# Routing-gate logits: two token halves on separate PSUM partition groups, a narrower copy to SBUF, and the transposes that follow

A Trainium2 kernel in raw Bass, reviewed for correctness before it was run.

## The reference

~~~python
import numpy as np
import jax
import jax.numpy as jnp
def _softmax(x, axis=-1):
    return jax.nn.softmax(x, axis=axis)
def _gelu(x):
    return jax.nn.gelu(x, approximate=True)
def _silu(x):
    return jax.nn.silu(x)
def _sigmoid(x):
    return jax.nn.sigmoid(x)
def _layernorm(x, axis=-1, eps=1e-05):
    m = jnp.mean(x, axis=axis, keepdims=True)
    v = jnp.var(x, axis=axis, keepdims=True)
    return (x - m) / jnp.sqrt(v + eps)
def _scatter_add(tgt, idx, src, axis=0):
    return tgt.at[idx].add(src)
def _segment_sum(src, seg, n):
    return jax.ops.segment_sum(src, seg, n)
kernel_name = 'mk_conv_preact_d2_conv_nchw1024_r4_b82f04'
def setup_inputs(seed: int=0):
    np.random.seed(seed)
    _w = jnp.asarray
    def _rec_inputs():
        import jax
        import jax.numpy as jnp
        _gk = jax.random.key(seed)
        x = -7.109e-06 + 0.09999 * jax.random.normal(jax.random.fold_in(_gk, 1), (16, 256, 16, 16), jnp.float32)
        return x
    x = _rec_inputs()
    def _L0_conv_setup():
        import jax, jax.numpy as jnp
        import numpy as np
        B, N, Fh, T, K, C = (16, 256, 16, 16, 3, 16)
        def _col_softmax(S):
            return jax.nn.softmax(S, axis=1)
        key = jax.random.key(seed)
        ks = jax.random.split(key, 16)
        rn = lambda k, shape, s: jax.random.normal(k, shape, dtype=jnp.float32) * s
        x = rn(ks[0], (B, N, Fh, T), 0.1)
        cheb = rn(ks[1], (K, N, N), 1.0 / np.sqrt(N))
        Theta = rn(ks[2], (K, Fh, C), (2.0 / (Fh + C)) ** 0.5)
        W1 = rn(ks[3], (T,), T ** (-0.5))
        W2 = rn(ks[4], (Fh, T), (2.0 / (Fh + T)) ** 0.5)
        W3 = rn(ks[5], (Fh,), Fh ** (-0.5))
        b_s = jnp.zeros((1, N, N), jnp.float32)
        V_s = rn(ks[6], (N, N), N ** (-0.5))
        U1 = rn(ks[7], (N,), N ** (-0.5))
        U2 = rn(ks[8], (Fh, N), (2.0 / (Fh + N)) ** 0.5)
        U3 = rn(ks[9], (Fh,), Fh ** (-0.5))
        b_e = jnp.zeros((1, T, T), jnp.float32)
        V_e = rn(ks[10], (T, T), T ** (-0.5))
        tw = rn(ks[11], (C, C, 1, 3), (2.0 / (C * 3)) ** 0.5)
        tb = jnp.zeros((C,), jnp.float32)
        rw = rn(ks[12], (C, Fh), (2.0 / Fh) ** 0.5)
        rb = jnp.zeros((C,), jnp.float32)
        gamma = jnp.ones((C,), jnp.float32)
        beta = jnp.zeros((C,), jnp.float32)
        return dict(x=x, cheb=cheb, Theta=Theta, W1=W1, W2=W2, W3=W3, b_s=b_s, V_s=V_s, U1=U1, U2=U2, U3=U3, b_e=b_e, V_e=V_e, tw=tw, tb=tb, rw=rw, rb=rb, gamma=gamma, beta=beta)
    _L0_conv_all = _L0_conv_setup()
    _L0_conv_in = {k: v for k, v in _L0_conv_all.items() if k in ('cheb', 'Theta', 'W1', 'W2', 'W3', 'b_s', 'V_s', 'U1', 'U2', 'U3', 'b_e', 'V_e', 'tw', 'tb', 'rw', 'rb', 'gamma', 'beta')}
    del _L0_conv_all
    def _L1_conv_setup():
        import jax, jax.numpy as jnp
        import numpy as np
        B, C, H, W = (2, 256, 16, 16)
        E, TOP_K = (8, 2)
        FFN = C
        key = jax.random.key(seed)
        ks = jax.random.split(key, 5)
        s = 0.02
        return {'hidden_states': jax.random.normal(ks[0], (B, C, H, W), jnp.float32), 'gate_w': jax.random.normal(ks[1], (E, C), jnp.float32) * s, 'w1': jax.random.normal(ks[2], (E, FFN, C), jnp.float32) * s, 'w2': jax.random.normal(ks[3], (E, C, FFN), jnp.float32) * s, 'w3': jax.random.normal(ks[4], (E, FFN, C), jnp.float32) * s}
    _L1_conv_all = _L1_conv_setup()
    _L1_conv_in = {k: v for k, v in _L1_conv_all.items() if k in ('gate_w', 'w1', 'w2', 'w3')}
    del _L1_conv_all
    return {'x': x, 'L0_conv_cheb': _L0_conv_in['cheb'], 'L0_conv_Theta': _L0_conv_in['Theta'], 'L0_conv_W1': _L0_conv_in['W1'], 'L0_conv_W2': _L0_conv_in['W2'], 'L0_conv_W3': _L0_conv_in['W3'], 'L0_conv_b_s': _L0_conv_in['b_s'], 'L0_conv_V_s': _L0_conv_in['V_s'], 'L0_conv_U1': _L0_conv_in['U1'], 'L0_conv_U2': _L0_conv_in['U2'], 'L0_conv_U3': _L0_conv_in['U3'], 'L0_conv_b_e': _L0_conv_in['b_e'], 'L0_conv_V_e': _L0_conv_in['V_e'], 'L0_conv_tw': _L0_conv_in['tw'], 'L0_conv_tb': _L0_conv_in['tb'], 'L0_conv_rw': _L0_conv_in['rw'], 'L0_conv_rb': _L0_conv_in['rb'], 'L0_conv_gamma': _L0_conv_in['gamma'], 'L0_conv_beta': _L0_conv_in['beta'], 'L1_conv_gate_w': _L1_conv_in['gate_w'], 'L1_conv_w1': _L1_conv_in['w1'], 'L1_conv_w2': _L1_conv_in['w2'], 'L1_conv_w3': _L1_conv_in['w3']}
def reference(x, L0_conv_cheb, L0_conv_Theta, L0_conv_W1, L0_conv_W2, L0_conv_W3, L0_conv_b_s, L0_conv_V_s, L0_conv_U1, L0_conv_U2, L0_conv_U3, L0_conv_b_e, L0_conv_V_e, L0_conv_tw, L0_conv_tb, L0_conv_rw, L0_conv_rb, L0_conv_gamma, L0_conv_beta, L1_conv_gate_w, L1_conv_w1, L1_conv_w2, L1_conv_w3):
    import jax
    import jax.numpy as jnp
    def _L0_conv_ref(x, cheb, Theta, W1, W2, W3, b_s, V_s, U1, U2, U3, b_e, V_e, tw, tb, rw, rb, gamma, beta):
        import jax, jax.numpy as jnp
        import numpy as np
        B, N, Fh, T, K, C = (16, 256, 16, 16, 3, 16)
        def _col_softmax(S):
            return jax.nn.softmax(S, axis=1)
        lhs = jnp.einsum('bnft,n->btf', x, U1) @ U2
        rhs = jnp.einsum('f,bnft->bnt', U3, x)
        prod = jnp.einsum('btn,bns->bts', lhs, rhs)
        E = jnp.einsum('kj,bij->bik', V_e, jax.nn.sigmoid(prod + b_e))
        E = _col_softmax(E)
        x_tat = jnp.einsum('bnfj,bjt->bnft', x, E)
        lhs2 = jnp.einsum('bnft,t->bnf', x_tat, W1) @ W2
        rhs2 = jnp.einsum('f,bnft->btn', W3, x_tat)
        prod2 = jnp.einsum('bnt,btm->bnm', lhs2, rhs2)
        S = jnp.einsum('kj,bij->bik', V_s, jax.nn.sigmoid(prod2 + b_s))
        S = _col_softmax(S)
        out = jnp.zeros((B, N, C, T), x.dtype)
        for k in range(cheb.shape[0]):
            r = jnp.einsum('mn,bmn,bmft->bnft', cheb[k], S, x)
            out = out + jnp.einsum('bnft,fo->bnot', r, Theta[k])
        sg = jax.nn.relu(out)
        tc = jax.lax.conv_general_dilated(sg.transpose(0, 2, 1, 3), tw, (1, 1), ((0, 0), (1, 1)), dimension_numbers=('NCHW', 'OIHW', 'NCHW'))
        tc = (tc + tb[None, :, None, None]).transpose(0, 2, 1, 3)
        res = jnp.einsum('bnft,of->bnot', x, rw) + rb[None, None, :, None]
        y = jax.nn.relu(res + tc)
        mu = jnp.mean(y, axis=-1, keepdims=True)
        var = jnp.var(y, axis=-1, keepdims=True)
        return (y - mu) / jnp.sqrt(var + 1e-05) * gamma + beta
    def _L1_conv_ref(hidden_states, gate_w, w1, w2, w3):
        import jax, jax.numpy as jnp
        import numpy as np
        B, C, H, W = (2, 256, 16, 16)
        E, TOP_K = (8, 2)
        FFN = C
        b, c = (hidden_states.shape[0], hidden_states.shape[1])
        space = hidden_states.shape[2:]
        x = jnp.transpose(hidden_states, (0, 2, 3, 1)).reshape(-1, c)
        logits = x @ gate_w.T
        probs = jax.nn.softmax(logits.astype(jnp.float32), axis=-1)
        rw, sel = jax.lax.top_k(probs, TOP_K)
        rw = rw / jnp.sum(rw, axis=-1, keepdims=True)
        rw = rw.astype(x.dtype)
        combine = jnp.sum(jax.nn.one_hot(sel, E, dtype=x.dtype) * rw[..., None], axis=1)
        out = jnp.zeros_like(x)
        for e in range(E):
            h = jax.nn.gelu(x @ w1[e].T, approximate=False) * (x @ w3[e].T)
            out = out + combine[:, e:e + 1] * (h @ w2[e].T)
        out = out.reshape(b, *space, c)
        return jnp.transpose(out, (0, 3, 1, 2))
    def _gn(v, G=32, eps=1e-05):
        B_, C_, H_, W_ = v.shape
        g = v.reshape(B_, G, C_ // G, H_, W_)
        m = jnp.mean(g, axis=(2, 3, 4), keepdims=True)
        s = jnp.var(g, axis=(2, 3, 4), keepdims=True)
        return ((g - m) / jnp.sqrt(s + eps)).reshape(v.shape)
    def _ln_c(v, eps=1e-06):
        m = jnp.mean(v, axis=1, keepdims=True)
        s = jnp.var(v, axis=1, keepdims=True)
        return (v - m) / jnp.sqrt(s + eps)
    def _ln_t(v, eps=1e-05):
        m = jnp.mean(v, axis=-1, keepdims=True)
        s = jnp.var(v, axis=-1, keepdims=True)
        return (v - m) / jnp.sqrt(s + eps)
    def _to_tokens(v):
        B_, C_, H_, W_ = v.shape
        return v.reshape(B_, C_, H_ * W_).transpose(0, 2, 1)
    def _from_tokens(t, like):
        B_, C_, H_, W_ = like.shape
        return t.transpose(0, 2, 1).reshape(B_, C_, H_, W_)
    x = x + _L0_conv_ref(_gn(x), L0_conv_cheb, L0_conv_Theta, L0_conv_W1, L0_conv_W2, L0_conv_W3, L0_conv_b_s, L0_conv_V_s, L0_conv_U1, L0_conv_U2, L0_conv_U3, L0_conv_b_e, L0_conv_V_e, L0_conv_tw, L0_conv_tb, L0_conv_rw, L0_conv_rb, L0_conv_gamma, L0_conv_beta)
    x = x + _L1_conv_ref(_gn(x), L1_conv_gate_w, L1_conv_w1, L1_conv_w2, L1_conv_w3)
    return x
_drawn_inputs = setup_inputs
def setup_inputs(seed=0):
    import zlib
    import numpy as np
    out = dict(_drawn_inputs(seed))
    spreads = {'L0_conv_b_s': (0.0, 0.8),
     'L0_conv_b_e': (0.0, 0.8),
     'L0_conv_tb': (0.0, 0.1),
     'L0_conv_rb': (0.0, 0.1),
     'L0_conv_gamma': (1.0, 0.2),
     'L0_conv_beta': (0.0, 0.1)}
    factors = {'L0_conv_cheb': 8.0,
     'L0_conv_Theta': 8.0,
     'L0_conv_W1': 8.0,
     'L0_conv_W2': 8.0,
     'L0_conv_W3': 8.0,
     'L0_conv_V_s': 8.0,
     'L0_conv_U1': 8.0,
     'L0_conv_U2': 8.0,
     'L0_conv_U3': 8.0,
     'L0_conv_V_e': 8.0,
     'L0_conv_tw': 8.0,
     'L1_conv_gate_w': 4.551,
     'L1_conv_w1': 4.073,
     'L1_conv_w2': 3.937,
     'L1_conv_w3': 3.953}
    for name, (base, spread) in spreads.items():
        noise = np.random.default_rng([zlib.crc32(name.encode()), seed]).standard_normal(out[name].shape)
        drawn = base * np.exp(spread * noise) if base else spread * noise
        out[name] = jnp.asarray(drawn.astype(out[name].dtype))
    for name, factor in factors.items():
        out[name] = (out[name] * factor).astype(out[name].dtype)
    return out
~~~

## The kernel before

This version passed the check below.

Parts that the change does not touch are left out, as marked.

~~~python
from contextlib import ExitStack
import concourse.bass as bass
from concourse import mybir
F32 = mybir.dt.float32
I32 = mybir.dt.int32
BF16 = mybir.dt.bfloat16
ALU = mybir.AluOpType
ACT = mybir.ActivationFunctionType
AX = mybir.AxisListType.X
P = 128
B, N, F, T = 16, 256, 16, 16
C = N // P
FT = F * T
TH = P // F
H = FT // P
K = 3
BAND = (TH + 1) * F
GB = 8
GROUPS = B // GB
LOADS = 4
PAIRS = GB // 2
E = 8
TT = FT // P
TOKENS = B * FT
CAP = TOKENS + P
ROW = N + 2
TILES = 2 * TOKENS // P + E
EPS = 1e-5
BITS = E.bit_length() - 1
AHEAD = 7
RUN = 2 * TOKENS // P + E - 1
SLOTS = 4
START = 2
ID, TRI, ONE, GRP = 0, P, 2 * P, 3 * P
BLK = 4 * P
DSC = BLK + TH + 4
EBASE = DSC + E
TIDX = EBASE + E
PCOL = TIDX + TILES + AHEAD
REP = PCOL + 1
NCONST = REP + FT
SIZES = dict(theta=K * 16, rw=16, tw=3 * 16, w2=T, w3=1, tb=16, rb=16, gamma=T, beta=T,
             u3=F, uu=C * 48, gate=C * E, vet=T, bet=T, w1=1)
COL, NSMALL = {}, 0
for _name, _size in SIZES.items():
    COL[_name] = NSMALL
    NSMALL += _size
NV = C * 16 + C
MAGIC = 1597463007.0
# ... lines 50 to 81 left out
def build(nc, x, consts, small, cheb, vst, bst, w13t, w2t, xrows, yrows, out):
    with ExitStack() as ctx:
        def sb(name, shape, dt=F32):
            return ctx.enter_context(nc.sbuf_tensor(name, [P] + shape, dt))
        def sem(name):
            return ctx.enter_context(nc.semaphore(name))
        bank = [ctx.enter_context(nc.psum_tensor(f"bank{i}", [P, 512], F32)) for i in range(8)]
        cst = sb("cst", [NCONST])
        sml = sb("sml", [NSMALL])
        xs = sb("xs", [B, C, FT])
        xT = sb("xT", [B, H, N])
        xTb = sb("xTb", [2, H, N])
# ... lines 94 to 98 left out
        w2 = sb("w2", [E, C, N])
        thetabd = sb("thetabd", [K, TH, 16])
        rwbd = sb("rwbd", [TH, 16])
        convm = sb("convm", [H, BAND])
        convt = sb("convt", [2, BAND])
        negb = sb("negb", [16])
        tri = sb("tri", [P], BF16)
        one = sb("one", [P], BF16)
        vq = sb("vq", [5, NV])
        vr = sb("vr", [NV])
        i16w1 = sb("i16w1", [T + 1])
        zs, As, xs1 = 2 * C * K * H * P, 2 * C * K * N, GB * C * FT
        work = sb("work", [zs + As + 2 * C * FT])
        z = work[:, 0:zs].rearrange("p (b c k h n) -> p b c k h n", b=2, c=C, k=K, h=H)
        A = work[:, zs:zs + As].rearrange("p (b c k n) -> p b c k n", b=2, c=C, k=K)
        y = work[:, zs + As:].rearrange("p (b c n) -> p b c n", b=2, c=C)
        xn = work[:, 0:xs1].rearrange("p (b c n) -> p b c n", b=GB, c=C)
        uq = work[:, xs1:xs1 + GB * FT].rearrange("p (j f) -> p j f", f=F)
        st6 = sb("st6", [GB * C, 6])
        mv = sb("mv", [GB * C, 2])
        gd = sb("gd", [4, GB * C])
        gr = sb("gr", [2, GB * C])
        ca = sb("ca", [2, GB, T])
        ej = sb("ej", [GB, T + 1])
        eb = sb("eb", [3, GB, T])
        es = sb("es", [4, GB])
        mk = sb("mk", [F])
        gh = sb("gh", [B, H, 48])
        lr = sb("lr", [2, 2 * N])
        sg = sb("sg", [2, C, N])
        nmx = sb("nmx", [2, 2, C])
        es2 = sb("es2", [2, 2, C])
        pe_ = sb("pe_", [C, N])
        pn = sb("pn", [C, N])
        sgT = sb("sgT", [H, N])
        sq = sb("sq", [C, FT])
        s1 = sb("s1", [C, 16])
        yg = sb("yg", [C, FT])
        st62 = sb("st62", [C, 6])
        mv2 = sb("mv2", [C, 2])
        gd2 = sb("gd2", [4, C])
        gr2 = sb("gr2", [2, C])
        xn2 = sb("xn2", [C, FT])
        xtok = sb("xtok", [2, TT, ROW])
        tok = sb("tok", [TT])
        lgT = sb("lgT", [FT])
        mb = sb("mb", [TT, E], BF16)
        rt = sb("rt", [12, TT, E])
        r2 = sb("r2", [10, TT])
        wts = sb("wts", [B, 2, TT])
        cnt = sb("cnt", [E])
        slotf = sb("slotf", [2, TT])
        slot = sb("slot", [2, 2, TT], I32)
        ci = sb("ci", [2, E], I32)
        nt = sb("nt", [3, E])
        NT = TILES + AHEAD
        ge = work[:, 0:2 * NT * E].rearrange("p (a t e) -> p a t e", a=2, t=NT)
        pk = work[:, 2 * NT * E:2 * NT * E + 5 * NT].rearrange("p (a t) -> p a t", a=5)
        tb3 = sb("tb3", [5, NT])
        itab = sb("itab", [2, NT], I32)
        filli = sb("filli", [E], I32)
        fillf = sb("fillf", [E])
        fill = sb("fill", [ROW])
        dest = sb("dest", [4, 1], I32)
        room = xT[:].rearrange("p b h n -> p (b h n)")
        used = [0]
        def over_xT(*shape):
            size = 1
            for d in shape:
                size *= d
            a = room[:, used[0]:used[0] + size]
            used[0] += size
            names = " ".join("abcd"[:len(shape)])
            return a.rearrange(f"p ({names}) -> p {names}", **dict(zip(names.split(), shape)))
        xt = over_xT(SLOTS, ROW)
        xc = over_xT(2, C, P)
        gl = over_xT(2, C, P)
        hh = over_xT(2, C, P)
        hT = over_xT(2, C, P)
        yo = over_xT(4, N)
        dn = over_xT(2, 4, 1)
        used[0] = 0
        yy = over_xT(4, 2, TT, N)
        ym = over_xT(4, TT, N)
        ys = over_xT(2, TT, N)
        oo = over_xT(2, C, FT)
        ld_c = sem("ld_c"); ld_w = sem("ld_w"); ld_m = sem("ld_m")
        ld_x = [sem(f"ld_x{i}") for i in range(LOADS)]
        wkp = sem("wkp"); consts_ready = sem("consts_ready"); zeros_ready = sem("zeros_ready")
        a_v = sem("a_v"); a_hv = sem("a_hv"); a_w = sem("a_w")
        a_stat = sem("a_stat"); a_mean = sem("a_mean"); a_q = sem("a_q"); a_var = sem("a_var"); a_nb = sem("a_nb")
# ... lines 190 to 193 left out
        names = ("b_gh b_lr b_pr b_bs b_th b_L b_max b_exp b_rec b_pn b_tr b_A b_z b_zc b_main b_relu b_conv "
                 "b_y b_cen b_sq b_var b_dn b_x1 b_st b_g1 b_q b_g2 b_nb b_xn b_tk b_tkc b_gt b_gtc b_lg "
                 "b_sh b_ex b_M b_pf b_slot b_sc b_gb b_xb").split()
        s = {n: sem(n) for n in names}
# ... lines 198 to 206 left out
        d_o = sem("d_o"); d_st = [sem("d_st0"), sem("d_st1")]
        cs = lambda a, n: cst[:, a:a + n]
        sm = lambda name: sml[:, COL[name]:COL[name] + SIZES[name]]
        ident = cs(ID, P)
        blk = cs(BLK + 2, TH)
        x_v = x.rearrange("b (c p) f t -> p b c (f t)", p=P)
        out_v = out.rearrange("b (c p) f t -> p b c (f t)", p=P)
        y_v = yrows[0:2 * TOKENS, :].rearrange("(w b k p) n -> p w b k n", w=2, b=B, k=TT)
        def fill_behind(eng, experts):
            for e in experts:
# ... lines 217 to 220 left out
        def _(sp):
            sp.dma_start(cst[:], consts).then_inc(ld_c, 16)
            sp.dma_start(sml[:], small).then_inc(ld_c, 16)
            n = B // LOADS
# ... lines 225 to 237 left out
            for q in range(2):
                sp.wait_ge(sc_done[q], 16 * 2 * TT * (B // 2))
            def load_tile(t, q):
                r = sp.value_load(itab[0:1, 1, bass.ds(t, 1)], min_val=0, max_val=E * CAP)
# ... lines 242 to 271 left out
            landed(3, B // 4)
        @block.tensor
        def _(pe):
            mm = nc.tensor.matmul
            for n in "b_gh b_pr b_L b_tr b_z b_main b_conv b_g1 b_g2 b_tk b_gt b_lg b_pf".split():
                pe.sem_inc(s[n], START)
# ... lines 278 to 280 left out
            def norm_mean(g):
                pe.wait_ge(a_stat, g + 1)
                mm(bank[0][:, 0:GB * C], cs(GRP, P), mv[:, :, 0], start=True, stop=True).then_inc(a_mean, 1)
            def norm_var(g):
                pe.wait_ge(a_q, g + 1)
                mm(bank[0][:, 0:GB * C], cs(GRP, P), gd[:, 2], start=True, stop=True).then_inc(a_var, 1)
            def turn_x(g, j):
                pe.wait_ge(a_xnv, GB * g + (j + 1))
                pe.wait_ge(a_xna, GB * g + (j + 1))
                pe.wait_ge(a_xT, GB * g + (j + 1))
                for h in range(H):
                    for c in range(C):
                        last = nc.tensor.transpose(bank[1 + j % 2][:, (h * C + c) * P:(h * C + c + 1) * P],
                                                   xn[:, j, c, h * P:(h + 1) * P], ident)
                last.then_inc(a_tr, 1)
            def through_u(g, jj):
# ... lines 297 to 299 left out
                for c in range(C):
                    last = mm(bank[3 + jj % 2][0:48, :], sm("uu")[:, c * 48:(c + 1) * 48], xn[:, 2 * jj:2 * jj + 2, c],
                              start=(c == 0), stop=(c == C - 1))
                last.then_inc(a_uq, 1)
# ... lines 304 to 307 left out
            def temporal_product(g):
# ... lines 309 to 311 left out
                for j in range(GB):
                    last = mm(bank[5][0:T, j * T:(j + 1) * T], ca[0:T, 0, j], ca[0:T, 1, j], start=True, stop=True)
                last.then_inc(a_pr, 1)
            def temporal_logits(g):
                pe.wait_ge(a_th, g + 1)
                pe.nop(nofuse=True)
                mm(bank[5][0:T, 0:GB * T], sml[0:T, COL["vet"]:COL["vet"] + T],
                   eb[0:T, 1].rearrange("p b t -> p (b t)"), start=True, stop=True).then_inc(a_er, 1)
            def turn_attention(g):
                pe.wait_ge(a_et, g + 1)
                pe.nop(nofuse=True)
                for j in range(GB):
                    last = mm(bank[6][0:T, j * (T + 1):(j + 1) * (T + 1)], eb[0:T, 0, j], i16w1[0:T, :],
                              start=True, stop=True)
                last.then_inc(a_ej, 1)
            def spread(g):
                pe.wait_ge(a_ec, g + 1)
                for h in range(H):
                    last = mm(bank[7][:, h * GB * (T + 1):(h + 1) * GB * (T + 1)],
                              cst[0:T, REP + h * P:REP + (h + 1) * P], ej[0:T].rearrange("p b t -> p (b t)"),
                              start=True, stop=True)
                last.then_inc(a_rep, 1)
# ... lines 334 to 353 left out
            def mix(b, p):
# ... lines 355 to 358 left out
                for h in range(H):
                    last = mm(bank[0][0:48, 0:N], ghb[:, p, h], xT[:, b, h], start=(h == 0), stop=(h == H - 1))
                last.then_inc(s["b_gh"], 1)
            def product(b, p):
                pe.wait_ge(s["b_lr"], done(b))
                pe.wait_ge(s["b_exp"], done(b - 1))
                for c in range(C):
                    last = mm(bank[1][:, c * N:(c + 1) * N], lr[0:T, p, N + c * P:N + (c + 1) * P],
                              lr[0:T, p, 0:N], start=True, stop=True)
                last.then_inc(s["b_pr"], 1)
            def logits(b, p):
                pe.wait_ge(s["b_th"], done(b))
                for c in range(C):
                    for j in range(C):
                        last = mm(bank[1][:, c * N:(c + 1) * N], vs[:, j, c * P:(c + 1) * P], sg[:, p, j],
                                  start=(j == 0), stop=(j == C - 1))
                last.then_inc(s["b_L"], 1)
            def turn_softmax(b, p):
# ... lines 377 to 380 left out
                for m in range(C):
                    for n in range(C):
                        last = nc.tensor.transpose(bank[3][:, m * N + n * P:m * N + (n + 1) * P],
                                                   pn[:, n, m * P:(m + 1) * P], ident)
                last.then_inc(s["b_tr"], 1)
            def features(b, p, c):
                pe.wait_ge(s["b_xb"], done(b))
                for h in range(H):
                    pe.wait_ge(s["b_zc"], (b * 4 + (c * H + h)) + (START - 1))
                    mm(bank[4 + h][:, 0:K * P], xTb[:, p, h, c * P:(c + 1) * P],
                       thetabd[:].rearrange("p k t o -> p (k t o)"), start=True, stop=True).then_inc(s["b_z"], 1)
            def graph(b, p, h, c):
                if h == 0 and c == 0:
                    pe.wait_ge(s["b_A"], done(b))
                    pe.wait_ge(s["b_zc"], (b * 4 + 4) + START)
                    pe.wait_ge(s["b_relu"], done(b - 1))
                for k in range(K):
                    last = mm(bank[6][:, h * N:(h + 1) * N], z[:, p, c, k, h], A[:, p, c, k],
                              start=(c == 0 and k == 0), stop=(c == C - 1 and k == K - 1))
                if h == H - 1 and c == C - 1:
                    last.then_inc(s["b_main"], 1)
            def conv(b, p):
                pe.wait_ge(s["b_relu"], done(b))
                pe.wait_ge(s["b_y"], done(b - 1))
                for c in range(C):
                    o = bank[7][:, c * FT:(c + 1) * FT]
                    for h in range(H):
                        mm(o[:, h * P:(h + 1) * P], xTb[:, p, h, c * P:(c + 1) * P],
                           rwbd[:].rearrange("p t o -> p (t o)"), start=(c == 0 and h == 0), stop=False,
                           skip_group_check=True)
                    for h in range(H):
                        a = h * (FT - BAND)
                        last = mm(o[:, a:a + BAND], sgT[:, h, c * P:(c + 1) * P], convm[:, h],
                                  start=False, stop=(c == C - 1 and h == H - 1), skip_group_check=True)
                last.then_inc(s["b_conv"], 1)
            def gn_mean(b, p):
                pe.wait_ge(s["b_st"], done(b))
                pe.wait_ge(s["b_slot"], done(b - 2))
                mm(bank[2][:, 0:C], cs(GRP, P), mv2[:, :, 0], start=True, stop=True).then_inc(s["b_g1"], 1)
            def gn_var(b, p):
                pe.wait_ge(s["b_q"], done(b))
                mm(bank[2][:, 0:C], cs(GRP, P), gd2[:, 2], start=True, stop=True).then_inc(s["b_g2"], 1)
            def tokens(b, p):
                pe.wait_ge(s["b_xn"], done(b))
                pe.wait_ge(s["b_lr"], done(min(b + 4, B - 1) if isinstance(b, int) else b + 4))
                pe.wait_ge(s["b_A"], done(min(b + 3, B - 1) if isinstance(b, int) else b + 3))
                for c in range(C):
                    last = mm(bank[3][0:E, 0:FT], sm("gate")[:, c * E:(c + 1) * E], xn2[:, c], start=(c == 0),
                              stop=(c == C - 1))
                last.then_inc(s["b_gt"], 1)
                for k in range(TT):
                    for c in range(C):
                        last = nc.tensor.transpose(bank[0][:, k * N + c * P:k * N + (c + 1) * P],
                                                   xn2[:, c, k * P:(k + 1) * P], ident)
                last.then_inc(s["b_tk"], 1)
            def turn_logits(b, p):
                pe.wait_ge(s["b_gtc"], done(b))
                pe.nop(nofuse=True)
                for k in range(TT):
                    last = nc.tensor.transpose(bank[3][:, FT + k * E:FT + (k + 1) * E], lgT[0:E, k * P:(k + 1) * P],
                                               cst[0:E, ID:ID + E])
                last.then_inc(s["b_lg"], 1)
            def prefix(b, p):
                pe.wait_ge(s["b_nb"], done(min(b + 1, B - 1) if isinstance(b, int) else b + 1))
                pe.wait_ge(s["b_M"], done(b))
                mm(bank[2][:, 64:64 + E], tri[:], mb[:, 0], start=True, stop=True)
                mm(bank[2][:, 72:72 + E], tri[:], mb[:, 1], start=True, stop=False)
                mm(bank[2][:, 72:72 + E], one[:], mb[:, 0], start=False, stop=True)
                mm(bank[2][:, 80:80 + E], one[:], mb[:, 0], start=True, stop=False)
                mm(bank[2][:, 80:80 + E], one[:], mb[:, 1], start=False, stop=True).then_inc(s["b_pf"], 1)
            def turn(i, q, ahead2, ahead1, now, back1, back2, back3):
                if ahead1:
                    logits(i + 1, 1 - q)
                if now:
                    graph(i, q, 0, 0)
                    graph(i, q, 0, 1)
                if ahead2:
                    mix(i + 2, q)
                if back2:
                    gn_mean(i - 2, q)
                if now:
                    graph(i, q, 1, 0)
                if ahead1:
                    turn_softmax(i + 1, 1 - q)
                if back2:
                    gn_var(i - 2, q)
                if now:
                    graph(i, q, 1, 1)
                if ahead1:
                    features(i + 1, 1 - q, 0)
                if ahead2:
                    product(i + 2, q)
                if now:
                    conv(i, q)
                if ahead1:
                    features(i + 1, 1 - q, 1)
                if back3:
                    prefix(i - 3, 1 - q)
                if back2:
                    tokens(i - 2, q)
                if back2:
                    turn_logits(i - 2, q)
            pe.wait_ge(consts_ready, 1)
            pe.wait_ge(ld_w, 48)
            pe.wait_ge(a_gh, GROUPS)
            schedule(pe, turn)
            pe.wait_ge(ld_m, 32)
            pe.wait_ge(tables, 1)
            def transpose_rows(t, k, turns):
                pe.wait_ge(c_ld[k % SLOTS], 16 * (turns + 1))
                pe.wait_ge(c_xc, t + START - 1)
                for c in range(C):
                    last = nc.tensor.transpose(bank[k % 2][:, c * P:(c + 1) * P],
                                               xt[:, k % SLOTS, c * P:(c + 1) * P], ident)
                last.then_inc(c_tr, 1)
# ... lines 496 to 498 left out
            def up(t, q, e):
                pe.wait_ge(c_xc, t + (1 + START))
                pe.wait_ge(c_h, t + START - 1)
                for c in range(C):
                    last = mm(bank[2 + q][:, :], xc[:, q, c], w13[:, e, c].rearrange("p w n -> p (w n)"),
                              start=(c == 0), stop=(c == C - 1))
                last.then_inc(c_up, 1)
            def turn_hidden(t, q):
                pe.wait_ge(c_h, t + (1 + START))
                pe.wait_ge(c_hc, t + START - 1)
                for f in range(C):
                    last = nc.tensor.transpose(bank[6 + q][:, f * P:(f + 1) * P], hh[:, q, f], ident)
                last.then_inc(c_ht, 1)
            def down(t, q, e):
                pe.wait_ge(c_hc, t + (1 + START))
                pe.wait_ge(c_y, t + START - 1)
                for f in range(C):
                    last = mm(bank[4 + q][:, 0:N], hT[:, q, f], w2[:, e, f], start=(f == 0), stop=(f == C - 1))
                last.then_inc(c_dn, 1)
            e = experts(0)
# ... lines 519 to 539 left out
            with pe.Fori(0, B // 2) as i:
                for q in range(2):
# ... lines 542 to 544 left out
                    for c in range(C):
                        for k in range(TT):
                            last = nc.tensor.transpose(bank[6 + q][:, c * FT + k * P:c * FT + (k + 1) * P],
                                                       ys[:, q, k, c * P:(c + 1) * P], ident)
                    last.then_inc(d_tr, 1)
        @block.scalar
        def _(act):
            for n in "b_lr b_th b_exp b_relu b_sq b_xn b_ex b_zc b_xb b_tkc b_gtc b_pn".split():
                act.sem_inc(s[n], START)
            act.sem_inc(a_xT, START)
            nc.scalar.preload_act_table(ACT.Exp)
            def normalise_x(g, j):
                if j == 0:
                    act.wait_ge(a_nb, g + 1)
                if g:
                    act.wait_ge(a_tr, GB * (g - 1) + (j + 1 + START))
                    act.wait_ge(a_uq, PAIRS * (g - 1) + (j // 2 + 1))
                nc.scalar.activation(
                    xn[:, j, 1].rearrange("p (t f) -> p f t", f=F),
                    xs[:, GB * g + j, 1].rearrange("p (f t) -> p f t", t=T), ACT.Identity,
                    bias=gr[:, 1, j * C + 1:j * C + 2], scale=gr[:, 0, j * C + 1:j * C + 2]).then_inc(a_xna, 1)
            def copy_x(g, j):
                act.wait_ge(a_tr, GB * g + (j + 1 + START))
                nc.scalar.copy(xT[:, GB * g + j].rearrange("p h n -> p (h n)"), bank[1 + j % 2][:, :]).then_inc(a_xT, 1)
            def temporal_tanh(g):
                act.wait_ge(a_pb, g + 1)
                nc.scalar.activation(eb[0:T, 1], eb[0:T, 0], ACT.Tanh, scale=0.5).then_inc(a_th, 1)
            def temporal_exp(g):
                act.wait_ge(a_es, g + 1)
                nc.scalar.activation(eb[0:T, 2], eb[0:T, 0], ACT.Exp, scale=0.5).then_inc(a_ex, 1)
            def normalise_and_copy(g, first, end):
                for j in range(first, end):
                    if j < GB:
                        normalise_x(g, j)
                    if j >= 2:
                        copy_x(g, j - 2)
            normalise_and_copy(0, 0, GB + 2)
            normalise_and_copy(1, 0, 4)
            temporal_tanh(0)
            normalise_and_copy(1, 4, 6)
            temporal_exp(0)
            normalise_and_copy(1, 6, GB + 2)
            temporal_tanh(1)
            temporal_exp(1)
            def copy_mix(b, p):
                act.wait_ge(s["b_gh"], done(b))
                act.wait_ge(s["b_pr"], done(b - 2))
                nc.scalar.copy(lr[0:T, p, 0:N], bank[0][0:T, 0:N])
                nc.scalar.copy(lr[0:T, p, N:2 * N], bank[0][32:32 + T, 0:N]).then_inc(s["b_lr"], 1)
            def fetch_xT(b, p):
                act.wait_ge(s["b_conv"], done(b - 2))
                nc.scalar.copy(xTb[:, p], xT[:, b]).then_inc(s["b_xb"], 1)
            def copy_tokens(b, p):
                act.wait_ge(s["b_gt"], done(b))
                nc.scalar.copy(lgT[0:E], bank[3][0:E, 0:FT]).then_inc(s["b_gtc"], 1)
                act.wait_ge(s["b_tk"], done(b))
                act.wait_ge(s["b_sc"], done(b - 2))
                nc.scalar.copy(xtok[:, p, :, 0:N], bank[0][:, :].rearrange("p (k n) -> p k n", k=TT)
                               ).then_inc(s["b_tkc"], 1)
            def tanh(b, p):
                act.wait_ge(s["b_bs"], done(b))
                nc.scalar.activation(sg[:, p], sg[:, p], ACT.Tanh, scale=0.5).then_inc(s["b_th"], 1)
            def exps(b, p):
                act.wait_ge(s["b_max"], done(b))
                for c in range(C):
                    ins = nc.scalar.activation(pe_[:, c], bank[1][:, c * N:(c + 1) * N], ACT.Exp,
                                               bias=nmx[:, p, 1, c:c + 1], scale=0.5,
                                               accum_out=es2[:, p, 0, c:c + 1])
                ins.then_inc(s["b_exp"], 1)
            def scale(b, p):
                act.wait_ge(s["b_rec"], done(b))
                act.wait_ge(s["b_tr"], done(b - 1))
                for c in range(C):
                    ins = nc.scalar.mul(pn[:, c], pe_[:, c], es2[:, p, 1, c:c + 1])
                ins.then_inc(s["b_pn"], 1)
            def copy_features(b, p, c):
                for h in range(H):
                    act.wait_ge(s["b_z"], (b * 4 + (c * H + h + 1)) + START)
                    nc.scalar.copy(z[:, p, c, :, h], bank[4 + h][:, 0:K * P].rearrange("p (k o) -> p k o", k=K)
                                   ).then_inc(s["b_zc"], 1)
            def relu(b, p):
                act.wait_ge(s["b_main"], done(b))
                act.wait_ge(s["b_conv"], done(b - 1))
                nc.scalar.activation(sgT[:], bank[6][:, :].rearrange("p (h n) -> p h n", h=H), ACT.Relu
                                     ).then_inc(s["b_relu"], 1)
            def square(b, p):
                act.wait_ge(s["b_cen"], done(b))
                act.wait_ge(s["b_var"], done(b - 1))
                nc.scalar.activation(sq[:], y[:, p], ACT.Square).then_inc(s["b_sq"], 1)
            def normalise(b, p):
                act.wait_ge(s["b_nb"], done(b))
                act.wait_ge(s["b_tk"], done(b - 1))
                for c in range(C):
                    ins = nc.scalar.activation(xn2[:, c], xs[:, b, c], ACT.Identity, bias=gr2[:, 1, c:c + 1],
                                               scale=gr2[:, 0, c:c + 1])
                ins.then_inc(s["b_xn"], 1)
            def route_exp(b, p):
                act.wait_ge(s["b_sh"], done(b))
                nc.scalar.activation(rt[:, 1], rt[:, 0], ACT.Exp).then_inc(s["b_ex"], 1)
            def turn(i, q, ahead2, ahead1, now, back1, back2, back3):
# ... lines 645 to 680 left out
            def copy_y(t, q):
                act.wait_ge(c_dn, t + (1 + START))
                act.wait_ge(c_out, t + 1)
                nc.scalar.copy(yo[:, t % 4], bank[4 + q][:, 0:N]).then_inc(c_y, 1)
            def copy_hidden(t, q):
                act.wait_ge(c_ht, t + (1 + START))
                act.wait_ge(c_dn, t + START - 1)
                nc.scalar.copy(hT[:, q].rearrange("p f k -> p (f k)"), bank[6 + q][:, 0:C * P]).then_inc(c_hc, 1)
            def step_c(t, q):
                gelu(t + 1, 1 - q)
# ... lines 691 to 702 left out
            def weigh_first(b):
                act.wait_ge(d_in, b + 1)
                if not isinstance(b, int):
                    act.wait_ge(d_s, b + (START - 3))
                for k in range(TT):
                    ins = nc.scalar.mul(ym[:, b % 4, k], yy[:, b % 4, 0, k], wts[:, b, 0, k:k + 1])
                ins.then_inc(d_ym, 1)
# ... lines 710 to 723 left out
        def _(pool):
# ... lines 725 to 733 left out
            nc.gpsimd.tensor_scalar(fill[:, N + 1:N + 2], cs(PCOL, 1), 0.0, -1.0, ALU.mult, ALU.add).then_inc(wkp, 1)
            for k in range(TT):
                ins = nc.gpsimd.tensor_scalar(tok[:, k:k + 1], cs(PCOL, 1), float(k * P), None, ALU.add)
                ins.then_inc(wkp, 1)
            pool.wait_ge(wkp, 5 + TT)
            pool.sem_inc(fill_ready, 1)
            pool.sem_inc(zeros_ready, 1)
            G = nc.gpsimd
            blk3 = lambda n: blk.rearrange("p (t u) -> p t u", u=1).to_broadcast([P, TH, n])
            over_t = lambda a: a.rearrange("p (u n) -> p u n", u=1).to_broadcast([P, TH, a.shape[1]])
            step = Steps(pool, wkp, 1, 5 + TT)
            step.per = H * 3 + K + 5
            for k in range(K):
                G.tensor_tensor(thetabd[:, k], over_t(sm("theta")[:, k * 16:(k + 1) * 16]), blk3(16), ALU.mult
                                ).then_inc(wkp, 1)
            G.tensor_tensor(rwbd[:], over_t(sm("rw")), blk3(16), ALU.mult).then_inc(wkp, 1)
            G.tensor_copy(tri[:], cs(TRI, P)).then_inc(wkp, 1)
            G.tensor_copy(one[:], cs(ONE, P)).then_inc(wkp, 1)
            step.n = K + 3
            step(G.tensor_tensor(negb[:], sm("tb"), sm("rb"), ALU.add))
            step(G.tensor_scalar(negb[:], negb[:], -1.0, None, ALU.mult))
            for h in range(H):
                def band(out_, dt):
                    q = BLK + dt + (1 - h)
                    on = cst[:, q:q + TH + 1].rearrange("p (t u) -> p t u", u=1).to_broadcast([P, TH + 1, 16])
                    w = sm("tw")[:, dt * 16:(dt + 1) * 16].rearrange("p (u n) -> p u n", u=1).to_broadcast([P, TH + 1, 16])
                    return G.tensor_tensor(out_.rearrange("p (t o) -> p t o", o=16), w, on, ALU.mult)
                band(convm[:, h], 0)
# ... lines 762 to 767 left out
            def ln_out(b, p):
# ... lines 769 to 771 left out
                flat = lambda a: a.rearrange("p c (o t) -> p (c o) t", t=T)
                step(nc.gpsimd.tensor_tensor(flat(yg[:]), flat(y[:, p]), over(sm("gamma")), ALU.mult))
                step(nc.gpsimd.tensor_tensor(flat(yg[:]), flat(yg[:]), over(sm("beta")), ALU.add))
                step.close()
                nc.gpsimd.tensor_tensor(xs[:, b], xs[:, b], yg[:], ALU.add).then_inc(s["b_x1"], 1)
            def scatter(b, q):
# ... lines 778 to 780 left out
                for w in range(2):
                    for k in range(TT):
                        pool.indirect_dma_start(
                            xrows, bass.IndirectOffsetOnAxis(ap=slot[:, q, w, k:k + 1], axis=0),
                            xtok[:, q, k], None).then_inc(sc_done[q], 16)
            def landed(q, b):
                pool.wait_ge(sc_done[q], (b + (2 - q)) * (16 * TT))
                pool.sem_inc(s["b_sc"], 1)
            def turn(i, q, ahead2, ahead1, now, back1, back2, back3):
# ... lines 790 to 819 left out
        def _(dve):
            V = nc.vector
# ... lines 822 to 824 left out
            V.tensor_copy(mk[0:32], sml[0:32, COL["u3"]:COL["u3"] + F])
            V.tensor_copy(mk[32:48], cst[32:48, ID + 32:ID + 48])
            V.tensor_copy(i16w1[0:T, 0:T], cst[0:T, ID:ID + T])
            V.tensor_copy(i16w1[0:T, T:T + 1], sml[0:T, COL["w1"]:COL["w1"] + 1])
            def reciprocal_root(step, v, out_):
# ... lines 830 to 846 left out
            GC = GB * C
# ... lines 848 to 909 left out
            def attend(g, step):
# ... lines 911 to 928 left out
                for h in range(H):
                    r7 = bank[7][:, h * GB * (T + 1):(h + 1) * GB * (T + 1)].rearrange("p (b t) -> p b t", b=GB)
                    gg = gh[:, GB * g:GB * (g + 1), h]
                    yield from step.then(V.tensor_copy(es[:, 3], r7[:, :, T]))
                    V.tensor_tensor(gg[:, :, 0:T], sm("w2").rearrange("p (u t) -> p u t", u=1).to_broadcast([P, GB, T]),
                                    es[:, 3].rearrange("p (b u) -> p b u", u=1).to_broadcast([P, GB, T]), ALU.mult)
                    yield from step.then(V.tensor_scalar(gg[:, :, 32:32 + T], r7[:, :, 0:T], sm("w3"), None, ALU.mult))
                step.close()
                dve.sem_inc(a_gh, 1)
# ... lines 938 to 984 left out
            def ln_a(b, p):
# ... lines 986 to 990 left out
                for c in range(C):
                    ins = V.tensor_tensor(y[:, p, c].rearrange("p (o t) -> p t o", t=T),
                                          bank[7][:, c * FT:(c + 1) * FT].rearrange("p (t o) -> p t o", o=16), nb, ALU.max)
                ins.then_inc(s["b_y"], 1)
                yield
# ... lines 996 to 1001 left out
            LN, GN = slice(0, C * 16), slice(C * 16, NV)
# ... lines 1003 to 1042 left out
            def gn_scale(b, p):
# ... lines 1044 to 1047 left out
                yield
            wide8 = lambda a: a.rearrange("p (k u) -> p k u", u=1).to_broadcast([P, TT, E])
            row8 = lambda a: a.rearrange("p (u e) -> p u e", u=1).to_broadcast([P, TT, E])
            def route_a(b, p):
                dve.wait_ge(s["b_lg"], done(b))
                dve.wait_ge(s["b_sc"], done(b - 2))
                V.tensor_copy(xtok[:, p, :, N], tok[:])
                step = Steps(dve, v_rt, b, 3)
                lg = bank[3][:, FT:FT + TT * E].rearrange("p (k e) -> p k e", k=TT)
                yield from step.then(V.tensor_reduce(r2[:, 0], lg, AX, ALU.max))
                yield from step.then(V.tensor_scalar(tok[:], tok[:], float(FT), None, ALU.add))
                yield from step.then(V.tensor_tensor(rt[:, 0], lg, wide8(r2[:, 0]), ALU.subtract))
                step.close()
# ... lines 1061 to 1087 left out
            def route_c(b, p):
                dve.wait_ge(s["b_pf"], done(b))
                step = Steps(dve, v_rt3, b, 5)
                pf = bank[2][:, 64:64 + TT * E].rearrange("p (k e) -> p k e", k=TT)
                yield from step.then(V.tensor_tensor(rt[:, 10], pf, row8(cnt[:]), ALU.add))
                V.tensor_tensor(cnt[:], cnt[:], bank[2][:, 80:80 + E], ALU.add)
# ... lines 1094 to 1157 left out
            step(V.tensor_copy(nt[:, 1], ci[:, 1]))
            step(V.tensor_tensor_scan(nt[:, 2], cst[:, ONE:ONE + E], nt[:, 1], 0.0, ALU.mult, ALU.add))
            tl = lambda a: a.rearrange("p (u e) -> p u e", u=1).to_broadcast([P, NT, E])
            ti = cs(TIDX, NT)
# ... lines 1162 to 1184 left out
            def copy_x(t, k):
# ... lines 1186 to 1193 left out
                V.tensor_tensor(dn[:, 1, m], dn[:, 0, m], xt[:, m, N:N + 1], ALU.add).then_inc(c_de, 1)
            def gate(t, q):
                dve.wait_ge(c_gl, t + 1)
                dve.wait_ge(c_ht, t + START - 1)
# ... lines 1198 to 1200 left out
            copy_x(1, 1)
            gate(0, 0)
            with dve.Fori(0, (RUN - 2) // 4) as i:
                for k in range(4):
                    copy_x(4 * i + (k + 2), k + 2)
                    gate(4 * i + (k + 1), (k + 1) % 2)
            for t in range((RUN - 2) // 4 * 4 + 2, RUN):
                copy_x(t, t)
# ... lines 1209 to 1251 left out
def kernel(**inputs):
# ... lines 1253 to 1261 left out
    down = lambda a: np.tile(a, (TH, 1))
    every = lambda a: np.tile(a.reshape(1, -1), (P, 1))
# ... lines 1264 to 1288 left out
    args = {k: nc.dram_tensor(f"{k}_in", v.shape, F32, kind="ExternalInput").ap() for k, v in arrays.items()}
    xrows = nc.dram_tensor("xrows", (E * CAP + P, ROW), F32, kind="Internal").ap()
    yrows = nc.dram_tensor("yrows", (2 * TOKENS + P, N), F32, kind="Internal").ap()
    out = nc.dram_tensor("out", (B, N, F, T), F32, kind="ExternalOutput").ap()
# ... lines 1293 to 1296 left out
~~~

## The change

The gate logits of one image are 8 experts by 256 tokens and used to lie on eight partitions across 256 columns. The change puts the two 128-token halves on partitions 0–7 and 64–71 of the same 128 columns, so the two halves use different column tiles of the PE array and ScalarE copies half as many columns. `lgT` shrinks to 128 columns, and each half is transposed from its own partitions with the matching diagonal block of the identity. The layout that the router reads from bank 3 stays the same.

~~~diff
--- before.py
+++ after.py
@@ -140,9 +140,9 @@
         gr2 = sb("gr2", [2, C])
         xn2 = sb("xn2", [C, FT])
         xtok = sb("xtok", [2, TT, ROW])
         tok = sb("tok", [TT])
-        lgT = sb("lgT", [FT])
+        lgT = sb("lgT", [P])
         mb = sb("mb", [TT, E], BF16)
         rt = sb("rt", [12, TT, E])
         r2 = sb("r2", [10, TT])
         wts = sb("wts", [B, 2, TT])
@@ -424,10 +424,11 @@
                 pe.wait_ge(s["b_xn"], done(b))
                 pe.wait_ge(s["b_lr"], done(min(b + 4, B - 1) if isinstance(b, int) else b + 4))
                 pe.wait_ge(s["b_A"], done(min(b + 3, B - 1) if isinstance(b, int) else b + 3))
                 for c in range(C):
-                    last = mm(bank[3][0:E, 0:FT], sm("gate")[:, c * E:(c + 1) * E], xn2[:, c], start=(c == 0),
-                              stop=(c == C - 1))
+                    for k in range(TT):
+                        last = mm(bank[3][64 * k:64 * k + E, 0:P], sm("gate")[:, c * E:(c + 1) * E],
+                                  xn2[:, c, k * P:(k + 1) * P], start=(c == 0), stop=(c == C - 1))
                 last.then_inc(s["b_gt"], 1)
                 for k in range(TT):
                     for c in range(C):
                         last = nc.tensor.transpose(bank[0][:, k * N + c * P:k * N + (c + 1) * P],
@@ -436,10 +437,10 @@
             def turn_logits(b, p):
                 pe.wait_ge(s["b_gtc"], done(b))
                 pe.nop(nofuse=True)
                 for k in range(TT):
-                    last = nc.tensor.transpose(bank[3][:, FT + k * E:FT + (k + 1) * E], lgT[0:E, k * P:(k + 1) * P],
-                                               cst[0:E, ID:ID + E])
+                    last = nc.tensor.transpose(bank[3][:, FT + k * E:FT + (k + 1) * E], lgT[64 * k:64 * k + E, :],
+                                               cst[64 * k:64 * k + E, ID + 64 * k:ID + 64 * k + E])
                 last.then_inc(s["b_lg"], 1)
             def prefix(b, p):
                 pe.wait_ge(s["b_nb"], done(min(b + 1, B - 1) if isinstance(b, int) else b + 1))
                 pe.wait_ge(s["b_M"], done(b))
@@ -595,9 +596,9 @@
                 act.wait_ge(s["b_conv"], done(b - 2))
                 nc.scalar.copy(xTb[:, p], xT[:, b]).then_inc(s["b_xb"], 1)
             def copy_tokens(b, p):
                 act.wait_ge(s["b_gt"], done(b))
-                nc.scalar.copy(lgT[0:E], bank[3][0:E, 0:FT]).then_inc(s["b_gtc"], 1)
+                nc.scalar.copy(lgT[0:64 + E], bank[3][0:64 + E, 0:P]).then_inc(s["b_gtc"], 1)
                 act.wait_ge(s["b_tk"], done(b))
                 act.wait_ge(s["b_sc"], done(b - 2))
                 nc.scalar.copy(xtok[:, p, :, 0:N], bank[0][:, :].rearrange("p (k n) -> p k n", k=TT)
                                ).then_inc(s["b_tkc"], 1)
~~~

## The check

The check is the build for the chip, then a run in the instruction-level simulator with its race detector on. The run must end, and the outputs must be finite and agree with the reference within bounds. The ways it can end:

A. it passes
B. a data race: two accesses to the same memory (SBUF, PSUM or DRAM) that nothing orders, a PSUM bank conflict among them
C. a semaphore race: a wait that different increments can meet, or an increment or clear that is not ordered with a wait and can change what the wait sees
D. deadlock or hang: instructions wait on each other for ever, whether the build finds the cycle, the simulator stops, or the run times out
E. NaN or inf turns up in an output or on the way
F. wrong values: finite, but they differ from the reference by more than the check allows
G. a read of memory that was never written or still holds another tile's data, or an access out of bounds
H. the build refuses the kernel: no space, an operand or instruction that the hardware rules do not allow, or a check of the builder such as low-precision accumulation
I. the chip stops the program with an error

## The review, before the run

**Layout and values.** `bank[3][64 * k:64 * k + E, 0:P]` holds expert e of token `k*P + p` at row `64k+e`, column p. The copy keeps rows and columns. The transpose takes `lgT[64 * k:64 * k + E, :]` with `cst[64 * k:64 * k + E, ID + 64 * k:ID + 64 * k + E]`, an 8×8 diagonal block on the same partitions. The result lands in `bank[3][:, FT + k * E:FT + (k + 1) * E]`, which `route_a` reads unchanged. Safe. The sums over c keep their order, so numerics are unchanged.

**Accumulation groups in `tokens`.** The issue order is (c0,k0 start), (c0,k1 start), (c1,k0), (c1,k1), so two groups are open in one bank. They lie in quadrants 0 and 2. The Trainium skill's PSUM page says that a start clears written-bits only over the bank and the quadrants written, so k1's start does not clear k0's bits. `skip_group_check` is not passed here, although `conv` passes it. A group check that ignored partitions would object, which is a small risk. Both matmuls have K=128 and differ only in column tile, and column tiles may share a bank.

**The wide copy.** `bank[3][0:64 + E, 0:P]` also reads rows 8–63, which the gate matmuls do not write. `turn_softmax` has already written the whole bank on all 128 partitions: at the first `tokens` (i=2), `turn_softmax(3)` ran earlier in the same turn. The values are finite softmax weights, and rows 8–63 of `lgT` are never read. `prefix`/`route_c` already read columns whose bits a later start cleared, so cleared bits do not spoil a read.

**Order on bank 3.**
- `tokens` waits for `b_A` of b+3, so the readers of the transposed softmax have finished. The copy waits for `b_gt`.
- After `b_gt` the PE writes only bank 0 until `pe.wait_ge(s["b_gtc"], done(b))`. The copy's extra quadrants therefore meet no PE write.
- The next `turn_softmax` follows that wait in PE order, and its guard against `route_a` is untouched.

**`lgT` reuse.** ScalarE overwrites it for b after `b_gt(b)`, which the PE raises after the transposes of b−1. Safe.

**Semaphores.** Still one `b_gt`, one `b_gtc` and one `b_lg` per image. `last` is the (c1,k1) matmul, and matmuls complete in program order. No wait changes, so no new deadlock.

**Legality.** Start partitions 0 and 64 are valid tile positions, and operand and identity agree in partition and shape. SBUF use falls.

**Least trusted place: `turn_logits`.** Before the change both transposes read partitions 0–7, which is one row tile, so they ran one after the other. Now k=0 reads rows 0–7 (row tile 0) and k=1 reads rows 64–71 (row tile 64). Nothing stands between them, since `pe.nop(nofuse=True)` comes before the loop.

The Trainium skill's TensorE page says that matmuls on different row tiles run concurrently, starting about 4 ns apart. Both write all 128 partitions of bank 3, at columns 256–263 and 264–271. The bytes are disjoint, but bank and quadrants are the same.

The PSUM page says that different row tiles must not write one bank at the same time and that software must order them. It reports an error from four fp32 columns per matmul upward, and these write eight. K=8 fits one 32-row tile in both cases, so both use the same tiling mode. The visible full-array matmuls have K=128, so they do not create this pairing.

Two banks for the halves, or a semaphore wait between the two transposes, would remove the hazard. The open question is whether the race detector models concurrency inside the PE or treats PE program order as sufficient.

Chances: A 36, B 47, C 1, D 1, E 1, F 4, G 3, H 6, I 1.

Forecast: B

## The result

The version failed with a data race.

~~~text
PsumBankConflict: PSUM bank conflict (core 0): PE WRITE(bank3) and the earlier PE WRITE(bank3) both use PSUM bank 3, partitions 0-31, and nothing orders them: the earlier instruction is PE instruction #261 and engine PE is only synchronized with PE instructions through #256. PSUM collision: two Tensor Engine matmuls from different row tiles (stationary operands at SBUF partitions 0 and 64, tiling mode 32x128) write the same PSUM bank quadrant (partitions 0-127 and 0-127) without ordering. The PE array runs different row tiles of one tiling mode concurrently; on trn2 this is NRT error 1004 (PSUM_COLLISION) at 4 or more fp32 columns per matmul and silently wrong sums at 1-2 columns. Order the two with a semaphore wait, or put them on different banks. (neuron-cc's scheduler fences such pairs, in a pass concourse does not run; Tile serializes the accesses to each PSUM bank.)
Prior Instruction I-870 :  PE Matmult out=[dt.float32@bank3_set+256:[[512, 128], [1, 8]]] in=[dt.float32@cst_set:[[876, 8], [1, 8]], dt.float32@lgT_set:[[128, 8], [1, 128]]] start_tensor_calc=True stop_tensor_calc=True is_transpose=True tile_size=(32, 128) tile_position=(0, 0) 
Current Instruction I-871 :  PE Matmult out=[dt.float32@bank3_set+264:[[512, 128], [1, 8]]] in=[dt.float32@cst_set+56128:[[876, 8], [1, 8]], dt.float32@lgT_set+8192:[[128, 8], [1, 128]]] start_tensor_calc=True stop_tensor_calc=True is_transpose=True tile_size=(32, 128) tile_position=(64, 0)  update:S[b_lg]++1
~~~

## The repair

A later version passed the same check. Against the failing version:

~~~diff
--- before.py
+++ after.py
@@ -431,22 +431,20 @@
                 last.then_inc(s["b_gt"], 1)
                 for k in range(TT):
                     for c in range(C):
                         last = nc.tensor.transpose(bank[0][:, k * N + c * P:k * N + (c + 1) * P],
                                                    xn2[:, c, k * P:(k + 1) * P], ident)
                 last.then_inc(s["b_tk"], 1)
             def turn_logits(b, p):
                 pe.wait_ge(s["b_gtc"], done(b))
                 pe.nop(nofuse=True)
-                for k in range(TT):
-                    last = nc.tensor.transpose(bank[3][:, FT + k * E:FT + (k + 1) * E], lgT[64 * k:64 * k + E, :],
-                                               cst[64 * k:64 * k + E, ID + 64 * k:ID + 64 * k + E])
-                last.then_inc(s["b_lg"], 1)
+                nc.tensor.transpose(bank[3][:, FT:FT + 64 + E], lgT[0:64 + E], cst[0:64 + E, ID:ID + 64 + E]
+                                    ).then_inc(s["b_lg"], 1)
             def prefix(b, p):
                 pe.wait_ge(s["b_nb"], done(min(b + 1, B - 1) if isinstance(b, int) else b + 1))
                 pe.wait_ge(s["b_M"], done(b))
                 mm(bank[2][:, 64:64 + E], tri[:], mb[:, 0], start=True, stop=True)
                 mm(bank[2][:, 72:72 + E], tri[:], mb[:, 1], start=True, stop=False)
                 mm(bank[2][:, 72:72 + E], one[:], mb[:, 0], start=False, stop=True)
                 mm(bank[2][:, 80:80 + E], one[:], mb[:, 0], start=True, stop=False)
                 mm(bank[2][:, 80:80 + E], one[:], mb[:, 1], start=False, stop=True).then_inc(s["b_pf"], 1)
             def turn(i, q, ahead2, ahead1, now, back1, back2, back3):
@@ -1048,19 +1046,19 @@
                                        op1=ALU.mult).then_inc(s["b_nb"], 1)
                 yield
             wide8 = lambda a: a.rearrange("p (k u) -> p k u", u=1).to_broadcast([P, TT, E])
             row8 = lambda a: a.rearrange("p (u e) -> p u e", u=1).to_broadcast([P, TT, E])
             def route_a(b, p):
                 dve.wait_ge(s["b_lg"], done(b))
                 dve.wait_ge(s["b_sc"], done(b - 2))
                 V.tensor_copy(xtok[:, p, :, N], tok[:])
                 step = Steps(dve, v_rt, b, 3)
-                lg = bank[3][:, FT:FT + TT * E].rearrange("p (k e) -> p k e", k=TT)
+                lg = bank[3][:, FT:FT + 64 * TT].rearrange("p (k e) -> p k e", k=TT)[:, :, 0:E]
                 yield from step.then(V.tensor_reduce(r2[:, 0], lg, AX, ALU.max))
                 yield from step.then(V.tensor_scalar(tok[:], tok[:], float(FT), None, ALU.add))
                 yield from step.then(V.tensor_tensor(rt[:, 0], lg, wide8(r2[:, 0]), ALU.subtract))
                 step.close()
                 dve.sem_inc(s["b_sh"], 1)
             def route_b(b, p):
                 dve.wait_ge(s["b_ex"], done(b))
                 step = Steps(dve, v_rt2, b, 18)
                 yield from step.then(V.tensor_reduce(r2[:, 1], rt[:, 1], AX, ALU.add))
~~~

## Which parts matter

Each of these was run through the same check:

- only the part of the repair at lines 440 to 443 (from `for k in range(TT):`) of the failing version: gave wrong values ("output 0 (16, 256, 16, 16): relative error 6.634e-01 (under 2e-2 is asked for); farthest at (2, 2, 13, 2): -1.6162261962890625 for 13.344017028808594")
- only the part of the repair at lines 1057 to 1057 (from `lg = bank[3][:, FT:FT + TT * E].rearrange("p (k e) -> p k e", k=TT)`) of the failing version: failed with a data race, as before

## Why

**The fault.** In `turn_logits` the loop issues two transposes, one per token half, with operands `lgT[64 * k:64 * k + E, :]` and `cst[64 * k:64 * k + E, ID + 64 * k:ID + 64 * k + E]`. With E = 8, k=0 contracts over partitions 0–7 and k=1 over partitions 64–71. The tool prints `tile_size=(32, 128) tile_position=(0, 0)` for the first and `tile_position=(64, 0)` for the second. These are two row tiles of one tiling mode, which the PE may run concurrently.

Both write all 128 partitions of bank 3, at `bank3_set+256` and `bank3_set+264`, eight fp32 columns each. The bytes are disjoint, but the bank and the quadrants are the same.

**What orders them.** Nothing between the two does. `pe.wait_ge(s["b_gtc"], done(b))` stands before the loop, and only the second transpose carries the `b_lg` increment. That wait covers PE work up to the last gate matmul of `tokens`, whose `b_gt` the ScalarE copy waits for.

The message's numbers fit. PE is synchronized through #256. TT × C = 4 transposes to bank 0 follow, then the k=0 transpose as #261, if the nop is not counted. The k=1 transpose comes next, with #261 unordered before it.

The version before the change read `lgT[0:E, k * P:(k + 1) * P]` for both halves. Both sat on row tile 0, so this pair of row tiles did not exist.

**The repair.** The part in `turn_logits` replaces the loop by one transpose of `lgT[0:64 + E]` with the 72×72 identity block. It writes `bank[3][:, FT:FT + 64 + E]`. One instruction has no partner in another row tile, so this removes the conflict itself and does not merely quiet the check.

The layout changes with it. Half 0 lands in columns 256–263 and half 1 in 320–327. Columns 264–319 hold the transposed rows 8–63, which carry no logits. The part in `route_a` follows: it views 128 columns as two groups of 64 and keeps the first E of each.

**What the part runs decide.**
- The `turn_logits` part alone ends with wrong values (relative error 6.634e-01). The race is gone, but `route_a` still takes half 1 from columns 264–271, which now hold rows 8–15 of `lgT`.
- The `route_a` part alone fails with the same race, because the two transposes remain.

So the first part is the cure and the second is its necessary layout partner.

**What is not at fault by itself.** The gate matmuls split over column positions 0 and 64, the two open accumulation groups in different quadrants, the wide copy `lgT[0:64 + E]` and the narrower `lgT` all stay as they are in the version that passed.

**Not settled.** A semaphore wait between the two transposes, or a different bank for one half, is what the message offers; neither was run. The message does not say which image was being processed.

## On a chip

It would very probably do harm on a chip: the Trainium skill's PSUM page reports that two TensorE writes from different row tiles of one tiling mode into one bank and quadrant raise error 1004 at four or more fp32 columns, and these transposes write eight. The tool message says the same. No run of this kernel on a chip is shown.

## The review in hindsight

The forecast was right. The deciding step compared start partitions before and after: "Now k=0 reads rows 0–7 (row tile 0) and k=1 reads rows 64–71 (row tile 64)". It then checked that nothing orders the two and that both outputs lie in bank 3 on all partitions. It also saw that disjoint columns do not help and that K=8 puts both in the same tiling mode, as the printed tile sizes confirm.

It left 36 for a pass because it could not tell whether the detector models concurrency inside the PE. The code cannot answer that, so the doubt was fair.

Its safe findings on the gate matmuls, the accumulation groups and the wide copy hold up, since all three remain in the version that passed. There the merged transpose does read rows 8–63 of `lgT`, but `route_a` skips the columns they land in. Of its two suggested cures, neither was run; the repair merged the transposes instead.

## What to carry to other kernels

When a change moves a small matmul or transpose operand to another partition group, work out the row tile of each PE instruction from the start partition and K, then look for a neighbour in another row tile that writes the same PSUM bank and quadrant. Disjoint columns and program order on the PE do not make such a pair safe when both use one tiling mode. Column tiles differ: outputs in different quadrants of one bank passed here. If the cure changes where the results lie in the bank, change the reader in the same edit, because the transpose part of the cure alone gave wrong values here.
